# A change to a kernel

A Trainium2 kernel in raw Bass. Each change is traced through the code before it is run; then its result is given, and at the end why.

## The inputs

The reference program's inputs, by name, type and shape:

~~~text
x: float32 [2, 2048, 512]
ctx_1024: float32 [2, 77, 512]
L0_attn_Wz: float32 [4, 512, 128]
L0_attn_bz: float32 [4, 128]
L0_attn_Wh: float32 [4, 512, 128]
L0_attn_bh: float32 [4, 128]
L0_attn_Wg: float32 [512, 512]
L0_attn_bg: float32 [512]
L0_xattn_Wq: float32 [512, 512]
L0_xattn_bq: float32 [512]
L0_xattn_Wk: float32 [512, 512]
L0_xattn_bk: float32 [512]
L0_xattn_Wv: float32 [512, 512]
L0_xattn_bv: float32 [512]
L0_xattn_Wo: float32 [512, 512]
L0_xattn_bo: float32 [512]
L0_ffn_gate_W: float32 [512, 4]
L0_ffn_gate_b: float32 [4]
L0_ffn_W1: float32 [4, 512, 512]
L0_ffn_b1: float32 [4, 512]
L0_ffn_g1: float32 [4, 512]
L0_ffn_be1: float32 [4, 512]
L0_ffn_W2: float32 [4, 512, 512]
L0_ffn_b2: float32 [4, 512]
L0_ffn_g2: float32 [4, 512]
L0_ffn_be2: float32 [4, 512]
~~~

## The kernel

This version passes the check below. Parts that the changes do not touch are left out, as marked.

~~~python
from contextlib import ExitStack
import numpy as np
import concourse.bass as bass
from concourse import mybir
F32, F32R, I32 = mybir.dt.float32, mybir.dt.float32r, mybir.dt.int32
ACT = mybir.ActivationFunctionType
ALU = mybir.AluOpType
AX = mybir.AxisListType
P = 128
B, S, D = 2, 2048, 512
T = B * S
KC = D // P
CH = 512
TPC = CH // P
NCH = T // CH
NT = T // P
CPB = S // CH
NH, DH = 16, 32
HPG = P // DH
SK = 77
GK = HPG * SK
U = 3
UK = -(-GK // U)
NE = 4
EPS = 1e-5
NEG = -(2.0 ** 99)
NSLOT = 2 * T // P + NE - 1
# ... lines 28 to 36 left out
def need(engine, semaphore, value):
    if isinstance(value, int) and value <= 0:
        return
    engine.wait_ge(semaphore, value)
def need_alone(engine, semaphore, value, passed):
    need(engine, semaphore, value)
    engine.sem_inc(passed, 1)
def decoder_layer(nc, io, out, scratch_kind="Internal"):
    ctx = ExitStack()
    with ctx:
# ... lines 47 to 54 left out
        x1_d = dram("x1_rows", [T, D], F32)
        xf_d = dram("xf_rows", [T + P, D], F32)
        slots_d = dram("slot_table", [NE * REG, 2], I32)
        vb_d = dram("v_blocks", [B, 2 * KC * U, UK, P], F32)
        ws_d = dram("expert_parts", [2 * NE, P, 2, KC, D], F32)
        x_v = io["x"].rearrange("b (c j p) f -> (b c) p j f", j=TPC, p=P)
        x1_v = x1_d.rearrange("(c j p) f -> c p j f", j=TPC, p=P)
        xf_v = xf_d[0:T, :].rearrange("(n p) f -> n p f", p=P)
        out_v = out[0:T, :].rearrange("(n p) f -> n p f", p=P)
# ... lines 64 to 66 left out
        def r_at(kb, n):
            return R[:, int(kb * KB_):int(kb * KB_) + n]
        def f_at(kb, n):
            return F[:, int(kb * KB_):int(kb * KB_) + n]
        def w_at(kb):
            return r_at(kb, 2 * KC * D).rearrange("p (a k f) -> p a k f", a=2, k=KC)
# ... lines 73 to 77 left out
        w_stage = r_at(132, 2 * D).rearrange("p (a f) -> p a f", a=2)
        zeros_r = r_at(132, 4 * KB_)
        ctxT = r_at(100, 2 * KC * B * SK).rearrange("p (a k n) -> p a k n", a=2, k=KC)
        v_r = r_at(116, B * 2 * D).rearrange("p (b a f) -> p b a f", b=B, a=2)
        ring = f_at(0, 3 * TPC * D).rearrange("p (r j f) -> p r j f", r=3, j=TPC)
        xn = f_at(24, TPC * D).rearrange("p (j f) -> p j f", j=TPC)
        za = f_at(32, 2 * CH).rearrange("p (i t) -> p i t", i=2)
        zb = f_at(36, 2 * CH).rearrange("p (i t) -> p i t", i=2)
        hT = f_at(40, KC * CH).rearrange("p (m t) -> p m t", m=KC)
        gate = f_at(48, 2 * CH).rearrange("p (i t) -> p i t", i=2)
        ghT = f_at(52, KC * CH).rearrange("p (m t) -> p m t", m=KC)
        w_raw = f_at(60, 2 * D).rearrange("p (i f) -> p i f", i=2)
        raw = [f_at(24 + 8 * i, KC * D).rearrange("p (k f) -> p k f", k=KC) for i in range(5)]
        ctx_rows = f_at(8, B * D).rearrange("p (b f) -> p b f", b=B)
        v_rows = f_at(12, B * D).rearrange("p (b f) -> p b f", b=B)
        bv_rows = f_at(16, D)
        prow = f_at(20, P)[0:NROWS]
        tab0 = f_at(18, TABW * 2).bitcast(I32).rearrange("p (n w) -> p n w", w=2)
        x1T, qT, outT = (w_at(16 * i) for i in range(3))
        pT = r_at(100, 2 * U * CH).rearrange("p (a u t) -> p a u t", a=2, u=U)
        vblk = r_at(112, 2 * KC * U * P).rearrange("p (a m u f) -> p a m u f", a=2, m=KC, u=U)
        mask_r = r_at(124, CPB * GK).rearrange("p (s g) -> p s g", s=CPB)
        ident_r = r_at(130, P)
        x1n = xn
        pb = [f_at(32 + 5 * i, TPC * GK).rearrange("p (j g) -> p j g", j=TPC) for i in range(2)]
        xf = f_at(50, TPC * D).rearrange("p (j f) -> p j f", j=TPC)
        base = f_at(58, 2 * D).rearrange("p (i f) -> p i f", i=2)
        xfT = f_at(42, TPC * KC * P).rearrange("p (j k t) -> p j k t", j=TPC, k=KC)
        bo_rows = f_at(62, D)
        weights = r_at(0, 4 * NE * KC * D).rearrange("p (e w a k f) -> p e w a k f", e=NE, w=2, a=2, k=KC)
# ... lines 108 to 118 stand in the diff
        before = sb("before", [P, P], F32)
        ones = sb("ones", [P, P], F32)
        causal = sb("causal", [P, SK], F32)
        tie = sb("tie", [P, NE, NE], F32)
        region0 = sb("region0", [P, NE], F32)
        tok_i = sb("token_ints", [P, TPC], I32)
        tok = sb("tokens", [P, TPC], F32)
        half = sb("minus_half", [P, TPC], F32)
        gate_w = sb("gate_w", [P, KC, NE], F32)
        gate_b = sb("gate_b", [P, NE], F32)
        smax = sb("score_max", [P, TPC * HPG], F32)
        nmax = sb("score_shift", [P, 2, TPC * HPG], F32)
        ssum = sb("score_sum", [P, 2, TPC * HPG], F32)
        srec = sb("score_rec", [P, 2, TPC * HPG], F32)
        st3 = sb("ln3_stats", [P, TPC, 6], F32)
        mv3 = sb("ln3_mean_var", [P, TPC, 2], F32)
        ve3 = sb("ln3_var_eps", [P, TPC], F32)
        rs3 = sb("ln3_rstd", [P, TPC], F32)
        gs = sb("gate_scores", [P, TPC, NE], F32)
        gcmp = sb("gate_compare", [P, 2, TPC, NE, NE], F32)
        rank = sb("gate_rank", [P, TPC, NE], F32)
# ... lines 140 to 148 left out
        slot_ix = sb("slot_rows", [P, 2, TPC], I32)
        payload = sb("slot_payload", [P, TPC, 2, 2], I32)
        plan_e = sb("plan_experts", [P, NSLOT + 3], I32)
        plan_row = sb("plan_rows", [P, NSLOT], I32)
        plan_pair = sb("plan_pairs", [P, (NSLOT + 1) // 2], I32)
# ... lines 154 to 157 left out
        tile_int = sb("tile_ints", [P, EARLY], I32)
        total = sb("expert_totals", [P, NE], F32)
        total_i = sb("expert_total_ints", [P, NE], I32)
# ... lines 161 to 164 left out
        gix = [sb(f"gather_rows{i}", [P, 1], I32) for i in range(2)]
        six = [sb(f"scatter_rows{i}", [P, 1], I32) for i in range(2)]
# ... lines 167 to 178 left out
        mean2 = sb("ln2_mean", [P, NT], F32)
        ve2 = sb("ln2_var_eps", [P, NT], F32)
        rs2 = sb("ln2_rstd", [P, NT], F32)
# ... lines 182 to 187 left out
        g_bank = [ps[:, i, :] for i in (6, 7)]
        cx_bank, m1_bank, m2_bank = ([ps[:, i, :] for i in pair] for pair in ((2, 4), (3, 6), (1, 7)))
        ch_bank = ps[:, 5, :]
        (const_ready, prow_in, ptr_done, pcol_ready, ctx_in, wk_in, wv_in, wz_in, wh_in, wg_in, bv_in,
         w_hi, w_lo, ctxT_done, ctxT_hi, ctxT_lo, k_done, k_hi, k_lo, v_done, v_ready, v_hi, v_lo,
         zero_out, vb_out, kzero, pool_step, dve_passed, pool_passed) = sems(
            "const_ready prow_in ptr_done pcol_ready ctx_in wk_in wv_in wz_in wh_in wg_in bv_in "
            "w_hi w_lo ctxT_done ctxT_hi ctxT_lo k_done k_hi k_lo v_done v_ready v_hi v_lo "
            "zero_out vb_out kzero pool_step dve_passed pool_passed")
        (x_in, ln1_stat, ln1_aggr, ln1_eps, ln1_rstd, xn_ready, a_t_done, xnT_hi, a_t_read, z_done,
         h_done, z_ready, b_ready, a_ready, h_ready, carry_ready, hT_hi, hT_lo, g_done, gate_ready, gh_ready,
         x1_out, ln2_stat, ln2_aggr, ln2_eps, ln2_rstd, split_hi, split_lo, split_out) = sems(
            "x_in ln1_stat ln1_aggr ln1_eps ln1_rstd xn_ready a_t_done xnT_hi a_t_read z_done "
            "h_done z_ready b_ready a_ready h_ready carry_ready hT_hi hT_lo g_done gate_ready gh_ready "
            "x1_out ln2_stat ln2_aggr ln2_eps ln2_rstd split_hi split_lo split_out")
        (consts_done, tok_ready, gw_in, bo_in, x1_in, vb_in, mask_ready, x1n_ready, x1b_ready, b_t_done, x1T_hi, b_t_read,
         mm_done, mm_read, qT_hi, s_done, s_read, smax_ready, shift_ready, p_rec, p_ready, pT_hi, outT_hi,
         ln3_stat, ln3_aggr, ln3_eps, ln3_rstd, xf_ready, base_ready, gs_ready, route, route_exp,
         scattered, prefill_ready, prefill_out) = sems(
            "consts_done tok_ready gw_in bo_in x1_in vb_in mask_ready x1n_ready x1b_ready b_t_done x1T_hi b_t_read "
# ... lines 208 to 217 stand in the diff
        slots_in = [sem(f"slots_in{i}") for i in range(2)]
        gix_ready, six_ready = sems("gix_ready six_ready")
        gathered = [sem(f"gathered{i}") for i in range(2)]
        added = [sem(f"added{i}") for i in range(2)]
        split_in = [sem(f"split_in{i}") for i in range(2)]
        xf_out = [sem(f"xf_out{i}") for i in range(TPC)]
        base_out = [sem(f"base_out{i}") for i in range(2)]
        def t_group(c):
            return 0 if isinstance(c, int) and c == 0 else 8 * c - 4
        def tg_group(c):
            return 8 * (NCH - 1) + 4 if isinstance(c, int) and c == NCH - 1 else 8 * c + 8
        A_T_GROUPS = 8 * NCH
        T_ORDER = "p00 p01 p02 x0 x1 x2 x3 p10 p11 p12 xf0 xf1 p20 p21 p22 xf2 xf3 p30 p31 p32".split()
        MM_ORDER = "o0 o1 r o2 v0 o3 q0 v1 q1 q2 v2 q3 g v3".split()
        LEAD = {id(T_ORDER): "x0 x1 x2 x3".split(), id(MM_ORDER): "q0 q1 q2 q3".split()}
        TAIL = {id(T_ORDER): "xf0 xf1 xf2 xf3".split(), id(MM_ORDER): "o0 o1 r o2 o3 g t".split()}
        def groups_of(order, c):
            if isinstance(c, int) and not 0 <= c < NCH:
                return [(g, i % 2) for i, g in enumerate((LEAD if c < 0 else TAIL)[id(order)])]
            n = c if isinstance(c, int) else 2
            return [(g, i % 2) for i, g in enumerate(order) if not (
                n == 0 and (g[0] in "go" or g[:2] == "xf") or n < 2 and g == "r"
                or n == NCH - 1 and (g[0] == "q" or g in ("x0", "x1", "x2", "x3")))]
        def in_front(order, c):
            if isinstance(c, int):
# ... lines 243 to 246 left out
        def t_num(c, name):
            return in_front(T_ORDER, c) + index_in(T_ORDER, c, name)
# ... lines 249 to 252 left out
        def last_in_bank(order, c, name):
            before_c = c - 1 if isinstance(c, int) else 1 if len(groups_of(order, 1)) == len(order) else 2
            own = groups_of(order, c)
            at = index_in(order, c, name)
            older = [] if isinstance(c, int) and c < 0 else groups_of(order, before_c)
# ... lines 258 to 264 left out
        def slot3(c):
            return ring[:, (c + NCH) % 3] if isinstance(c, int) else ring[:, bass.ds((c + NCH) % 3, 1)].rearrange(
                "p r j f -> p (r j) f")
        def expert_at(engine, i):
            return engine.value_load(plan_e[0:1, bass.ds(i, 1)], min_val=0, max_val=NE - 1)
        def experts_around(engine, n):
            packed = engine.value_load(plan_pair[0:1, bass.ds(n, 1)], min_val=0, max_val=NE ** 6 - 1)
            return [packed % NE] + [packed // NE ** k % NE for k in range(1, 5)] + [packed // NE ** 5]
        def tiles_of(engine, tile):
            for i in range(4):
                around = [expert_at(engine, t) if t >= 0 else None for t in range(i - 2, i + 3)]
                tile(i // 2, i % 2, around, NSLOT - 1 - i)
            engine.wait_ge(plan_ready, 2)
            with engine.Fori(2, (NSLOT - 5) // 2) as n:
                around = experts_around(engine, n)
                for u in range(2):
                    tile(n, u, around[u:u + 5], NSLOT)
            for i in range(NSLOT - 5, NSLOT):
                if i % 2 == 0:
                    around = experts_around(engine, i // 2)
                tile(i // 2, i % 2, around[i % 2:i % 2 + 5], NSLOT - 1 - i)
# ... lines 286 to 289 left out
        def _(sp):
# ... lines 291 to 302 left out
            for slot, name, loaded in ((0, "L0_attn_Wz", wz_in), (1, "L0_attn_Wh", wh_in)):
                for n in range(KC):
                    sp.dma_start(raw[slot][:, :, n * P:(n + 1) * P],
                                 io[name][n].rearrange("(k p) f -> p k f", p=P)).then_inc(loaded, 16)
# ... lines 307 to 312 left out
            sp.dma_start(xf_d[T:T + P, :], zeros_r[:, 0:D].bitcast(F32)).then_inc(zero_out, 16)
            sp.dma_start(out[T:T + P, :], zeros_r[:, 0:D].bitcast(F32)).then_inc(zero_out, 16)
# ... lines 315 to 317 left out
            for b in range(B):
                for part in (HI, LO):
                    rows = vb_d[b, part * KC * U:(part + 1) * KC * U].rearrange("(m u) r f -> m (u r) f", m=KC)
# ... lines 321 to 340 left out
            def a_chunk(c, last=False):
                for n in range(4):
                    if n == 2 and not (isinstance(c, int) and c == 0):
                        a_store(c - 1, prefetch=not isinstance(c, int))
                    need(sp, split_lo, 4 * c + n - 1)
                    if n < 2 and isinstance(c, int) and c == 0:
# ... lines 347 to 350 left out
                    src = src[e, kc] if isinstance(c, int) else src[bass.ds(e, 1), bass.ds(kc, 1)].rearrange(
                        "a b p f -> p (a b f)")
                    sp.dma_start(w_raw[:, n % 2], src).then_inc(split_in[n % 2], 16)
                    if not (isinstance(c, int) and c == 0 and n == 0):
                        store_piece(c if n else c - 1, (n - 1) % 4, 4 * c + n)
            def store_piece(c, n, count):
# ... lines 357 to 359 left out
                dst = ws_d[e2, :, :, kc, :] if isinstance(c, int) else ws_d[
                    bass.ds(e2, 1), :, :, bass.ds(kc, 1), :].rearrange("m p a k f -> p (m a k) f")
                sp.dma_start(dst, w_stage[:, :, :].bitcast(F32)).then_inc(split_out, 16)
            def a_store(c, prefetch=True):
                need(sp, ln2_stat, 4 * (c + 1))
                x1 = ring[:, c % 3] if isinstance(c, int) else ring[:, bass.ds(c % 3, 1)].rearrange(
                    "p r j f -> p (r j) f")
                dst = x1_v[c] if isinstance(c, int) else x1_v[bass.ds(c, 1)].rearrange("c p j f -> p (c j) f")
                sp.dma_start(dst, x1).then_inc(x1_out, 16)
                sp.wait_ge(x1_out, 16 * (c + 1))
                if isinstance(c, int) and c >= NCH - 3:
                    sp.dma_start(x1, x1_v[c - (NCH - 3)]).then_inc(x1_in, 16)
                if prefetch:
                    sp.wait_ge(x_in, 16 * (c + 3))
                    src = x_v[c + 3] if isinstance(c, int) else x_v[bass.ds(c + 3, 1)].rearrange(
                        "c p j f -> p (c j) f")
                    sp.dma_start(x1, src).then_inc(x_in, 16)
            a_chunk(0)
            with sp.Fori(1, NCH - 2) as c:
                a_chunk(c)
            a_chunk(NCH - 2)
            a_chunk(NCH - 1)
            store_piece(NCH - 1, 3, 4 * NCH)
            a_store(NCH - 1, prefetch=False)
            def load_v(c):
                need(sp, mm_done, mm_num(c - 1, "v3") + 1 if not (isinstance(c, int) and c == 0) else 0)
                b = c // CPB
# ... lines 387 to 401 stand in the diff
                    store_rows(c - 1)
                    if load:
                        sp.wait_ge(x1_in, 16 * (c + 2))
                        src = x1_v[c + 2] if isinstance(c, int) else x1_v[bass.ds(c + 2, 1)].rearrange(
                            "c p j f -> p (c j) f")
                        sp.dma_start(slot3(c + 2), src).then_inc(x1_in, 16)
            sp.wait_ge(w_lo, 7)
            sp.wait_ge(g_done, KC * NCH)
            sp.dma_start(bo_rows, io["L0_xattn_bo"].partition_broadcast(P)).then_inc(bo_in, 16)
            b_chunk(0, first=True)
            b_chunk(1)
            with sp.Fori(2, NCH - 2) as c:
                b_chunk(c)
            b_chunk(NCH - 2, load=False)
            load_v(NCH - 1)
            def load_expert(s):
# ... lines 418 to 426 stand in the diff
            load_expert(3)
            load_rows(b1_rows, "L0_ffn_b1")
            load_rows(g2_rows, "L0_ffn_g2")
            store_rows(NCH - 2)
            load_rows(b2_rows, "L0_ffn_b2")
            sp.wait_ge(s_done, 2 * KC * NCH)
# ... lines 433 to 450 stand in the diff
                need(sp, slots_in[u], 16 * n)
                sp.dma_start(tile_slots[:, bass.ds(i, 1), :].rearrange("p i w -> p (i w)"),
# ... lines 453 to 461 stand in the diff
            sp.wait_ge(plan_ready, 2)
            sp.wait_ge(scattered, 16 * 2 * NT)
            with sp.Fori(EARLY // 2, NSLOT // 2) as n:
                for u in range(2):
                    load_slots(n, u)
            load_slots(NSLOT // 2, 0)
        @block.tensor
        def _(pe):
            def product(dst, terms, n_k, stationary, moving):
                last = None
                for t, (a, b) in enumerate(terms):
                    for k in range(n_k):
                        last = nc.tensor.matmul(dst, stationary(a, k), moving(b, k), start=(t == 0 and k == 0),
                                                stop=(t == len(terms) - 1 and k == n_k - 1))
                return last
            pe.wait_ge(const_ready, 1)
            pe.wait_ge(prow_in, 16 * 7)
            nc.tensor.transpose(g_bank[0][:, 0:NROWS], prow[:, :], ident[0:NROWS, 0:NROWS]).then_inc(ptr_done, 1)
            pe.wait_ge(ctx_in, 16)
            for half_k in range(2):
# ... lines 482 to 576 left out
            def x1_to_features(c, at, ks):
                for k in ks:
# ... lines 579 to 584 left out
                    last.then_inc(b_t_done, 1)
            def queries(c, at, m):
                mm_free(at, f"q{m}")
                pe.wait_ge(b_t_read, t_num(c - 1, "x3") + 1)
                product(mb(at, f"q{m}"), TERMS, KC, lambda a, k: wq[:, a, k, m * P:(m + 1) * P],
                        lambda a, k: x1T[:, a, k, :]).then_inc(mm_done, 1)
            def scores(c, m, tiles):
# ... lines 592 to 595 left out
                for j in tiles:
                    for t, (a, a2) in enumerate(TERMS):
                        keys = kblk[:, a2, b, m, :] if isinstance(b, int) else kblk[:, a2, bass.ds(b, 1), m, :].rearrange(
# ... lines 599 to 601 left out
                    if j == 0:
                        s = c % CPB
                        last = nc.tensor.matmul(
                            s_banks[:, j, :], ident_r, mask_r[:, s, :] if isinstance(s, int) else
                            mask_r[:, bass.ds(s, 1), :].rearrange("p s g -> p (s g)"), start=False, stop=True)
                last.then_inc(s_done, 1)
            def probs_to_keys(c, m, parts):
                for u in parts:
# ... lines 610 to 616 left out
                    last.then_inc(b_t_done, 1)
            def attend(c, m):
                mm_free(c, f"v{m}")
                pe.wait_ge(vb_in, 16 * (c + 1))
                pe.wait_ge(pT_hi, 12 * c + U * (m + 1))
                for t, (a, a2) in enumerate(((HI, HI), (LO, HI), (HI, LO))):
                    if a2 == LO:
                        pe.wait_ge(b_t_read, t_num(c, f"p{m}{U - 1}") + 1)
                    for u in range(U):
                        n = min(UK, GK - u * UK)
                        last = nc.tensor.matmul(mb(c, f"v{m}"), vblk[0:n, a, m, u, :], pT[0:n, a2, u, :],
                                                start=(t == 0 and u == 0), stop=(t == len(TERMS) - 1 and u == U - 1))
# ... lines 629 to 637 left out
            def xf_to_features(c, at, j):
                t_free(at, f"xf{j}")
                pe.wait_ge(xf_ready, 4 * c + j + 1)
                for k in range(KC):
                    last = nc.tensor.transpose(tb(at, f"xf{j}")[:, k * P:(k + 1) * P], xf[:, j, k * P:(k + 1) * P],
                                               ident[:, :])
                last.then_inc(b_t_done, 1)
            def gate_scores(at, tiles=range(TPC)):
                if tiles[0] == 0:
                    mm_free(at, "g")
                for j in tiles:
                    pe.wait_ge(b_t_read, t_num(at, f"xf{j}") + 1)
# ... lines 650 to 654 left out
            def positions(c, at, name, totals=False):
                mm_free(at, name)
                pe.wait_ge(route, NROUTE * c + ROUTE_COUNTED)
                dst = mb(at, name)[:, 0:TPC * NE]
                nc.tensor.matmul(dst, before[:, :], sel[:, :, :].rearrange("p j e -> p (j e)"), start=True, stop=False)
                last = nc.tensor.matmul(dst, ones[:, :], counts[:, 0:TPC, :].rearrange("p j e -> p (j e)"),
# ... lines 661 to 754 left out
            def expert_product(dst, e, w, stationary, ready=None):
                for t, (a, a2) in enumerate(TERMS):
                    if a == LO and ready is not None:
                        pe.wait_ge(*ready)
                    for k in range(KC):
                        last = nc.tensor.matmul(
                            dst, stationary[:, a, k, :],
                            weights[:, bass.ds(e, 1), w, a2, k, :].rearrange("p e f -> p (e f)"),
                            start=(t == 0 and k == 0), stop=(t == len(TERMS) - 1 and k == KC - 1))
                return last
            def rows_in(n, u):
                i = 2 * n + u
                pe.wait_ge(gathered[u], 16 * (n + 1))
                need(pe, cx_lo, i - 1)
                for k in range(KC):
                    last = nc.tensor.transpose(cx_bank[u][:, k * P:(k + 1) * P], xg[u][:, k * P:(k + 1) * P], ident[:, :])
                last.then_inc(cx_done, 1)
            def first_product(i, u, e):
                pe.wait_ge(experts_ready, e + 1)
                pe.wait_ge(cx_lo, i + 1)
                need(pe, u1_ready, i - 1)
                expert_product(m1_bank[u], e, 0, xT).then_inc(m1_done, 1)
            def hidden_in(i, u):
                pe.wait_ge(n1_ready, i + 1)
                need(pe, relu_done, KC * i)
                for k in range(KC):
                    last = nc.tensor.transpose(ch_bank[:, k * P:(k + 1) * P], n1[u][:, k * P:(k + 1) * P], ident[:, :])
                last.then_inc(ch_done, 1)
# ... lines 783 to 794 left out
            pe.wait_ge(plan_ready, 1)
            pe.wait_ge(s_read, TPC * HPG * KC * NCH)
            pe.wait_ge(mm_read, mm_num(NCH, "t") + 1)
            pe.wait_ge(b_t_read, t_num(NCH, "xf3") + 1)
# ... lines 799 to 805 left out
        def _(act):
            def hi_part(dst, src):
                return nc.scalar.activation(dst, src, ACT.Copy)
# ... lines 809 to 812 left out
            for dst, src, loaded, count in ((wk, raw[3], wk_in, 16), (wv, raw[4], wv_in, 16)):
                act.wait_ge(loaded, count)
                hi_part(dst[:, HI], src).then_inc(w_hi, 1)
# ... lines 816 to 829 left out
            for dst, src, loaded, count in ((wh, raw[1], wh_in, 64), (wg, raw[2], wg_in, 16)):
                act.wait_ge(loaded, count)
                hi_part(dst[:, HI], src).then_inc(w_hi, 1)
# ... lines 833 to 866 left out
            for dst, src, loaded, used, count in ((wq, raw[3], wk_in, k_done, KC), (wo, raw[4], wv_in, v_done, B)):
                act.wait_ge(loaded, 32)
                act.wait_ge(used, count)
                hi_part(dst[:, HI], src).then_inc(w_hi, 1)
# ... lines 871 to 875 left out
            def x1_hi(c, ks):
                for k in ks:
                    act.wait_ge(b_t_done, t_num(c - 1, f"x{k}") + 1)
# ... lines 879 to 883 left out
            def exp_scores(c, m, tiles):
                for half_j in sorted({j // 2 for j in tiles if j % 2 == 0}):
                    act.wait_ge(shift_ready, 2 * (4 * c + m) + half_j + 1)
                if tiles[0] == 0:
                    need(act, p_rec, 4 * c + m - 1)
                    if m >= 2:
                        act.wait_ge(b_t_done, t_num(c, f"p{m - 2}{U - 1}") + 1)
                    elif not (isinstance(c, int) and c == 0):
                        act.wait_ge(b_t_done, t_num(c - 1, f"p{m + 2}{U - 1}") + 1)
# ... lines 893 to 898 left out
            def pT_hi_part(c, m, parts):
                for u in parts:
                    n = min(UK, GK - u * UK)
                    act.wait_ge(b_t_done, t_num(c, f"p{m}{u}") + 1)
# ... lines 903 to 976 left out
            def rows_hi(i, u):
                act.wait_ge(cx_done, i + 1)
                need(act, m1_done, i)
                hi_part(xT[:, HI].rearrange("p k t -> p (k t)"), cx_bank[u]).then_inc(cx_hi, 1)
            def hidden(i, e):
                act.wait_ge(ch_done, i + 1)
                need(act, hl_ready, i)
                for k in range(KC):
                    at = slice(k * P, (k + 1) * P)
                    nc.scalar.activation(hf[:, at], ch_bank[:, at], ACT.Relu,
                                         scale=pcol[:, bass.ds(e * KC + (ROW_G1 + k), 1)],
                                         bias=pcol[:, bass.ds(e * KC + (ROW_BE1 + k), 1)]).then_inc(relu_done, 1)
                need(act, m2_done, i)
                act.wait_ge(relu_done, KC * (i + 1))
                hi_part(hTc[:, HI].rearrange("p k t -> p (k t)"), hf).then_inc(hh_ready, 1)
            def weigh_rows(n, u):
# ... lines 993 to 995 left out
                nc.scalar.activation(y2[u], z2, ACT.Copy, scale=tile_slots[:, bass.ds(2 * n + u, 1), 1].bitcast(F32)).then_inc(y2_ready, 1)
            def c_tile(n, u, experts, after):
                i = 2 * n + u
                hidden(i, experts[2])
                if not (isinstance(i, int) and i < 2):
# ... lines 1001 to 1003 left out
            act.wait_ge(plan_ready, 1)
# ... lines 1005 to 1007 left out
            for i in (NSLOT - 2, NSLOT - 1):
                weigh_rows(i // 2, i % 2)
        @block.vector
        def _(dve):
            V = nc.vector
            def lo_part(dst, src, hi):
                return V.tensor_tensor(dst, src, hi.bitcast(F32), ALU.subtract)
# ... lines 1015 to 1024 left out
            for i, (dst, src) in enumerate(((wk, raw[3]), (wv, raw[4]))):
                dve.wait_ge(w_hi, i + 1)
                lo_part(dst[:, LO], src, dst[:, HI]).then_inc(w_lo, 1)
# ... lines 1028 to 1038 left out
            def xr(c, j):
                return ring[:, c % 3, j] if isinstance(c, int) else ring[:, bass.ds(c % 3, 1), j].rearrange(
# ... lines 1041 to 1052 left out
            def ln1_apply(c):
                dve.wait_ge(ln1_rstd, c + 1)
                need(dve, a_t_done, t_group(c - 1) + 4 if not (isinstance(c, int) and c == 0) else 0)
# ... lines 1056 to 1065 left out
            def carry_at(c, m, n):
                at = c + c // CPB + n
                return carry[:, m, at:at + 1] if isinstance(at, int) else carry[:, m, bass.ds(at, 1)]
# ... lines 1069 to 1092 left out
            def ln2_means(c):
# ... lines 1094 to 1097 left out
                t = bass.ds(4 * c, 4)
# ... lines 1099 to 1144 left out
            def w_low(n, dst, src):
                dve.wait_ge(w_hi, n)
                lo_part(dst[:, LO], src, dst[:, HI]).then_inc(w_lo, 1)
# ... lines 1148 to 1155 left out
            for i, (dst, src) in enumerate(((wq, raw[3]), (wo, raw[4]))):
                dve.wait_ge(w_hi, i + 6)
                lo_part(dst[:, LO], src, dst[:, HI]).then_inc(w_lo, 1)
# ... lines 1159 to 1168 left out
            def x1_rows_n(c):
                dve.wait_ge(x1_in, 16 * (c + 1))
                dve.wait_ge(ln2_rstd, c + 1)
                if not (isinstance(c, int) and c == 0):
                    dve.wait_ge(b_t_done, t_num(c - 2, "x3") + 1)
                for j in range(TPC):
                    t = 4 * c + j
                    V.tensor_scalar(x1n[:, j, :], slot3(c)[:, j, :], mean2[:, bass.ds(t, 1)], rs2[:, bass.ds(t, 1)],
# ... lines 1177 to 1201 left out
            def pT_lo_part(c, m, parts):
                for u in parts:
                    n = min(UK, GK - u * UK)
                    dve.wait_ge(pT_hi, 12 * c + U * m + u + 1)
# ... lines 1206 to 1209 left out
            def x2_rows(c, at, j):
                t = 4 * c + j
                dve.wait_ge(mm_done, mm_num(at, f"o{j}") + 1)
                dve.wait_ge(x1b_ready, t + 1)
# ... lines 1214 to 1216 left out
            def ln3_pair(c, i):
                need_alone(dve, ln3_stat, 4 * c + 2 * i + 2, dve_passed)
                need_alone(dve, xf_ready, 4 * (c - 1) + 2 * i + 2, dve_passed)
# ... lines 1220 to 1223 left out
            def ln3_apply(c, at, j):
                dve.wait_ge(ln3_rstd, 2 * c + j // 2 + 1)
                need(dve, xf_out[j], 16 * c)
                need(dve, base_ready, 4 * (c - 1) + j + 1)
                if not (isinstance(at, int) and at == 1):
                    dve.wait_ge(b_t_done, t_num(at - 1, f"xf{j}") + 1)
                V.tensor_scalar(xf[:, j, :], slot3(c)[:, j, :], mv3[:, j, 0:1], rs3[:, j:j + 1],
                                ALU.subtract, ALU.mult).then_inc(xf_ready, 1)
            def xf_features(c, at, j):
                dve.wait_ge(b_t_done, t_num(at, f"xf{j}") + 1)
                V.tensor_copy(xfT[:, j].rearrange("p k t -> p (k t)"), tb(at, f"xf{j}")).then_inc(b_t_read, 1)
# ... lines 1235 to 1301 left out
            class Plan:
                n = 0
                def __call__(self, instruction):
                    self.n += 1
                    instruction.then_inc(plan, 1)
                    dve.wait_ge(plan, self.n)
# ... lines 1308 to 1336 left out
            def plan_early():
# ... lines 1338 to 1343 left out
                dve.sem_inc(plan_ready, 1)
            def plan_late():
                expert_tiles(P - 1)
                plan_step(V.tensor_tensor(tiles[:, :], tiles[:, :], taken[:, :], ALU.subtract))
                plan_tiles(EARLY, NSLOT - EARLY, taken)
            def pack_plan():
                plan_step(V.memset(plan_e[:, NSLOT:], 0))
                pairs = plan_pair[:, 1:(NSLOT + 1) // 2]
                behind = NSLOT - 2
# ... lines 1353 to 1356 left out
                dve.sem_inc(plan_ready, 1)
# ... lines 1358 to 1478 left out
            def row_of(rows, e):
                return rows[:, bass.ds(e, 1), :].rearrange("p e f -> p (e f)")
            def rows_lo(i, u):
                dve.wait_ge(cx_hi, i + 1)
                lo_part(xT[:, LO].rearrange("p k t -> p (k t)"), cx_bank[u], xT[:, HI].rearrange("p k t -> p (k t)")).then_inc(
                    cx_lo, 1)
# ... lines 1485 to 1493 left out
            def hidden_rows(i, u, e):
                need(dve, n1_ready, i)
                dve.wait_ge(m1_done, i + 1)
                V.tensor_tensor(u1, m1_bank[u], row_of(b1_rows, e), ALU.add).then_inc(u1_ready, 1)
            def hidden_norm(i, u):
                dve.wait_ge(c1_rstd, i + 1)
                need(dve, ch_done, i - 1)
                V.tensor_scalar(n1[u], u1, c_mv[:, 0, 0:1], c_rs[:, 0:1], ALU.subtract, ALU.mult).then_inc(n1_ready, 1)
# ... lines 1502 to 1508 left out
            def out_norm(i, e):
# ... lines 1510 to 1512 left out
                V.scalar_tensor_tensor(z2, v2, c_rs[:, 1:2], row_of(be2_rows, e), ALU.mult,
                                       ALU.add).then_inc(z2_ready, 1)
            def c_tile(n, u, experts, after):
                i = 2 * n + u
                last = (n if u else n - 1), 1 - u
                early = i if isinstance(i, int) else 2
                if after >= 1:
                    statistics(i + 1, 0, u1, u1_ready, c1_stat)
                    moments(i + 1, 0, c1_stat, c1_aggr)
                if early >= 1:
                    out_rows(*last, experts[1])
                if after >= 1:
                    add_eps(i + 1, 0, c1_aggr, c1_eps)
                if early >= 2:
                    out_norm(i - 2, experts[0])
                if early >= 1:
                    statistics(i - 1, 1, u2[1 - u], u2_ready, c2_stat)
                if after >= 1:
                    hidden_norm(i + 1, 1 - u)
                if early >= 1:
                    moments(i - 1, 1, c2_stat, c2_aggr)
                if after >= 2:
                    hidden_rows(i + 2, u, experts[4])
                if early >= 1:
                    add_eps(i - 1, 1, c2_aggr, c2_eps)
                if after >= 3:
# ... lines 1539 to 1545 stand in the diff
            rows_lo(0, 0)
            plan_late()
            hidden_rows(0, 0, expert_at(dve, 0))
            rows_lo(1, 1)
            statistics(0, 0, u1, u1_ready, c1_stat)
            moments(0, 0, c1_stat, c1_aggr)
            add_eps(0, 0, c1_aggr, c1_eps)
            hidden_norm(0, 0)
# ... lines 1554 to 1559 stand in the diff
            out_rows(i // 2, i % 2, e)
            out_norm(i - 1, expert_at(dve, i - 1))
            statistics(i, 1, u2[i % 2], u2_ready, c2_stat)
            moments(i, 1, c2_stat, c2_aggr)
            add_eps(i, 1, c2_aggr, c2_eps)
            out_scale(i // 2, i % 2, e)
            out_norm(i, e)
        @block.gpsimd
        def _(pool):
            G = nc.gpsimd
            G.memset(half[:, :], -0.5)
            G.memset(causal[:, :], 0.0)
            G.memset(before[:, :], 1.0)
            G.memset(ones[:, :], 1.0)
            G.memset(tie[:, :, :], 0.0)
            for e in range(NE):
                G.memset(region0[:, e:e + 1], float(e * REG))
            G.iota(tok_i[:, :], pattern=[[P, TPC]], base=0, channel_multiplier=1)
            G.iota(tile_int[:, :], pattern=[[1, EARLY]], base=0, channel_multiplier=0)
            G.iota(tab0[:, :, 0], pattern=[[1, TABW]], base=0, channel_multiplier=TABW)
            G.memset(ident[:, :], 0.0).then_inc(pool_step, 1)
            pool.wait_ge(pool_step, 1)
            G.affine_select(out=ident[:, :], in_=ident[:, :], compare_op=ALU.not_equal, fill=1.0, base=0,
# ... lines 1583 to 1585 left out
            G.affine_select(out=causal[:, :], in_=causal[:, :], compare_op=ALU.is_ge, fill=NEG, base=0,
                            pattern=[[-1, SK]], channel_multiplier=1)
            G.affine_select(out=before[:, :], in_=before[:, :], compare_op=ALU.is_gt, fill=0.0, base=0,
# ... lines 1589 to 1593 left out
            def ln2_pow(c):
                t = bass.ds(4 * c, 4)
# ... lines 1596 to 1605 left out
            def add_bo(c):
                for j in range(TPC):
                    need_alone(pool, x1n_ready, 4 * c + j + 1, pool_passed)
                    G.tensor_tensor(slot3(c)[:, j, :], slot3(c)[:, j, :], bo_rows, ALU.add).then_inc(x1b_ready, 1)
            def normalise(c, m):
                pool.wait_ge(p_rec, 4 * c + m + 1)
                p3 = pb[m % 2].rearrange("p j (h s) -> p (j h) s", h=HPG)
                G.tensor_tensor(p3, p3, srec[:, m % 2, :].unsqueeze(2).to_broadcast([P, TPC * HPG, SK]),
                                ALU.mult).then_inc(p_ready, 1)
            def ln3_pow(c, i):
                pool.wait_ge(ln3_eps, 2 * c + i + 1)
                need(pool, xf_ready, 4 * (c - 1) + 2 * i + 2)
                pair = slice(2 * i, 2 * i + 2)
                G.tensor_tensor(rs3[:, pair], ve3[:, pair], half[:, 0:2], ALU.pow).then_inc(ln3_rstd, 1)
            def base_row(c, j):
                t = 4 * c + j
                need(pool, base_out[j % 2], 16 * (2 * c + j // 2))
                need_alone(pool, xf_ready, t + 1, pool_passed)
                G.tensor_tensor(base[:, j % 2, :], slot3(c)[:, j, :], xf[:, j, :], ALU.add).then_inc(base_ready, 1)
            def scatter(c, j):
                need_alone(pool, route, NROUTE * (c + 1), pool_passed)
                for k in range(2):
                    G.indirect_dma_start(slots_d, bass.IndirectOffsetOnAxis(slot_ix[:, k, j:j + 1], 0),
                                         payload[:, j, k, :], None).then_inc(scattered, 16)
            def b_turn(c, back=True, back3=True, ahead=True):
                normalise(c, 0)
                if back3:
                    scatter(c - 3, 0)
                    scatter(c - 3, 1)
# ... lines 1635 to 1637 left out
                if back3:
                    scatter(c - 3, 2)
                    scatter(c - 3, 3)
                if back:
                    ln3_pow(c - 1, 1)
                    base_row(c - 1, 0)
                    base_row(c - 1, 1)
                normalise(c, 2)
                if ahead:
                    add_bo(c + 1)
                if back:
                    base_row(c - 1, 2)
                    base_row(c - 1, 3)
                normalise(c, 3)
            pool.wait_ge(bo_in, 16)
            add_bo(0)
            pool.wait_ge(prefill_out, 16)
            b_turn(0, back=False, back3=False)
            b_turn(1, back3=False)
            b_turn(2, back3=False)
            with pool.Fori(3, NCH - 1) as c:
                b_turn(c)
            b_turn(NCH - 1, ahead=False)
            for j in range(TPC):
# ... lines 1662 to 1671 stand in the diff
                need(pool, gathered[u], 16 * n)
                need_alone(pool, slots_in[u], 16 * (n + 1), pool_passed)
                G.tensor_copy(gix[u][:, :], tile_slots[:, bass.ds(i, 1), 0]).then_inc(gix_ready, 1)
# ... lines 1675 to 1680 stand in the diff
                need_alone(pool, slots_in[u], 16 * (n + 1), pool_passed)
                G.tensor_copy(six[u][:, :], tile_slots[:, bass.ds(i, 1), 0]).then_inc(six_ready, 1)
                need(pool, added[1 - u], 16 * (n + u))
                need(pool, y2_ready, i + 1)
                need_alone(pool, six_ready, i + 1, pool_passed)
                G.indirect_dma_start(out, bass.IndirectOffsetOnAxis(six[u][:, 0:1], 0), y2[u], None,
                                     compute_op=ALU.add).then_inc(added[u], 16)
            def rstd(i, which, eps, done):
                pool.wait_ge(eps, i + 1)
                G.tensor_tensor(c_rs[:, which:which + 1], c_ve[:, which:which + 1], half[:, 0:1],
                                ALU.pow).then_inc(done, 1)
            def hidden_lo(i):
                pool.wait_ge(hh_ready, i + 1)
                G.tensor_tensor(hTc[:, LO].rearrange("p k t -> p (k t)"), hf,
                                hTc[:, HI].rearrange("p k t -> p (k t)").bitcast(F32), ALU.subtract).then_inc(hl_ready, 1)
            def c_tile(n, u, experts, after):
                i = 2 * n + u
                early = i if isinstance(i, int) else 2
                if early == 0:
                    hidden_lo(i)
                if after >= 1:
                    rstd(i + 1, 0, c1_eps, c1_rstd)
                if early:
                    hidden_lo(i)
                if early >= 2:
                    add_out(n - 1, u)
                if after >= 5:
# ... lines 1708 to 1719 stand in the diff
            scatter(NCH - 1, 1)
            gather(1, 1)
            scatter(NCH - 1, 2)
            gather(2, 0)
            scatter(NCH - 1, 3)
# ... lines 1725 to 1731 stand in the diff
            add_out((NSLOT - 1) // 2, (NSLOT - 1) % 2)
            pool.wait_ge(added[0], 16 * ((NSLOT + 1) // 2))
            pool.wait_ge(added[1], 16 * (NSLOT // 2))
def kernel(**inputs):
    import concourse.bacc as bacc
    from concourse.bass_utils import run_bass_kernel_spmd
    nc = bacc.Bacc("TRN2", target_bir_lowering=False, num_devices=1)
    arrays = {f"in_{name}": np.ascontiguousarray(array) for name, array in inputs.items()}
    io = {name: nc.dram_tensor(f"in_{name}", arrays[f"in_{name}"].shape, mybir.dt.from_np(arrays[f"in_{name}"].dtype),
                               kind="ExternalInput").ap() for name in inputs}
    out = nc.dram_tensor("out", [T + P, D], F32, kind="ExternalOutput").ap()
    decoder_layer(nc, io, out)
    result = run_bass_kernel_spmd(nc, [arrays], core_ids=[0]).results[0]["out"]
    return result[:T].reshape(B, S, D)
~~~

## The check

Each version is built for the chip and then run in the instruction-level simulator with its race detector on. The run must end, and the outputs must be finite and agree with the reference within bounds. A version can fail by a data race, a semaphore race, a deadlock, NaN or inf, wrong values, a read of memory that it has not written, or a refusal by the build. The simulator fills memory that was never written with NaN and refuses most reads of bytes that still belong to an earlier tile. The race detector takes semaphore waits and drains, with what follows from them, as order. Queue order serves between TensorE's matmuls and transposes, except in the row-tile case below; on another engine it does not order a compute instruction's write after an earlier compute instruction's read, whatever the distance. It also counts as data races, when nothing orders them, two engines on one PSUM bank and 32-partition quadrant, reads included; two matmuls from different row tiles of one tiling mode into one bank and quadrant; and two Pool instructions in which different Q7 cores both read or both write the same 16 partitions, the cores being counted from each operand's start partition. A wait on an engine's compute instruction covers its earlier compute instructions. Most reads of SBUF or PSUM bytes last written under another tensor's name are refused, padding included.

## Change 1, to the kernel above

~~~diff
--- before.py
+++ after.py
@@ -108,11 +108,11 @@
         xT = r_at(128, 2 * KC * P).rearrange("p (a k t) -> p a k t", a=2, k=KC)
         hTc = r_at(132, 2 * KC * P).rearrange("p (a k t) -> p a k t", a=2, k=KC)
         b1_rows, b2_rows, g2_rows, be2_rows = (f_at(kb, NE * D).rearrange("p (e f) -> p e f", e=NE)
-                                               for kb in (8, 16, 24, 32))
-        tile_slots = f_at(0, 2 * NSLOT).bitcast(I32).rearrange("p (i w) -> p i w", w=2)
+                                               for kb in (8, 16, 24, 0))
+        tile_slots = f_at(32, 2 * NSLOT).bitcast(I32).rearrange("p (i w) -> p i w", w=2)
         xg = [f_at(kb, D) for kb in (62, 40)]
         u1, hf, v2, z2 = (f_at(kb, D) for kb in (42, 46, 50, 52))
-        n1 = [f_at(kb, D) for kb in (2, 44)]
+        n1 = [f_at(kb, D) for kb in (34, 44)]
         u2 = [f_at(kb, D) for kb in (48, 58)]
         y2 = [f_at(kb, D) for kb in (54, 56)]
         ident = sb("ident", [P, P], F32)
@@ -208,10 +208,10 @@
             "mm_done mm_read qT_hi s_done s_read smax_ready shift_ready p_rec p_ready pT_hi outT_hi "
             "ln3_stat ln3_aggr ln3_eps ln3_rstd xf_ready base_ready gs_ready route route_exp "
             "scattered prefill_ready prefill_out")
-        (p1_in, plan, plan_ready, experts_ready, cx_done, cx_hi, cx_lo, m1_done, u1_ready, ch_done, relu_done,
+        (moe_rows_in, be2_in, plan, plan_ready, experts_ready, cx_done, cx_hi, cx_lo, m1_done, u1_ready, ch_done, relu_done,
          hh_ready, hl_ready, m2_done, u2_ready, c1_stat, c1_aggr, c1_eps, c1_rstd, n1_ready, c2_stat, c2_aggr, c2_eps,
          c2_rstd, v2_ready, z2_ready, y2_ready) = sems(
-            "p1_in plan plan_ready experts_ready cx_done cx_hi cx_lo m1_done u1_ready ch_done relu_done "
+            "moe_rows_in be2_in plan plan_ready experts_ready cx_done cx_hi cx_lo m1_done u1_ready ch_done relu_done "
             "hh_ready hl_ready m2_done u2_ready c1_stat c1_aggr c1_eps c1_rstd n1_ready c2_stat c2_aggr c2_eps "
             "c2_rstd v2_ready z2_ready y2_ready")
         w_in = [sem(f"w_in{i}") for i in range(2 * NE)]
@@ -387,15 +387,20 @@
                 src = vb_d[b] if isinstance(b, int) else vb_d[bass.ds(b, 1)].rearrange("b g r f -> (b g) r f")
                 sp.dma_start(vblk[0:UK].rearrange("p a m u f -> p (a m u) f").bitcast(F32),
                              src.rearrange("g r f -> r g f")).then_inc(vb_in, 16)
+            def store_xf(c, j):
+                t = 4 * c + j
+                need(sp, xf_ready, t + 1)
+                sp.dma_start(xf_v[t] if isinstance(t, int) else xf_v[bass.ds(t, 1)].rearrange("n p f -> p (n f)"),
+                             xf[:, j]).then_inc(xf_out[j], 16)
+            def store_base(c, j):
+                t = 4 * c + j
+                need(sp, base_ready, t + 1)
+                sp.dma_start(out_v[t] if isinstance(t, int) else out_v[bass.ds(t, 1)].rearrange("n p f -> p (n f)"),
+                             base[:, j % 2]).then_inc(base_out[j % 2], 16)
             def store_rows(c):
                 for j in range(TPC):
-                    t = 4 * c + j
-                    need(sp, xf_ready, t + 1)
-                    sp.dma_start(xf_v[t] if isinstance(t, int) else xf_v[bass.ds(t, 1)].rearrange("n p f -> p (n f)"),
-                                 xf[:, j]).then_inc(xf_out[j], 16)
-                    need(sp, base_ready, t + 1)
-                    sp.dma_start(out_v[t] if isinstance(t, int) else out_v[bass.ds(t, 1)].rearrange("n p f -> p (n f)"),
-                                 base[:, j % 2]).then_inc(base_out[j % 2], 16)
+                    store_xf(c, j)
+                    store_base(c, j)
             def b_chunk(c, first=False, load=True):
                 load_v(c)
                 if not first:
@@ -418,9 +423,9 @@
                 e, w = s // 2, s % 2
                 sp.dma_start(weights[:, e, w].rearrange("p a k f -> p (a k f)").bitcast(F32),
                              ws_d[s].rearrange("p a k f -> p (a k f)")).then_inc(w_in[s], 16)
-            def load_rows(dst, name):
+            def load_rows(dst, name, loaded=moe_rows_in):
                 sp.dma_start(dst, io[name].rearrange("e f -> (e f)").partition_broadcast(P).rearrange(
-                    "p (e f) -> p e f", e=NE)).then_inc(p1_in, 16)
+                    "p (e f) -> p e f", e=NE)).then_inc(loaded, 16)
             sp.wait_ge(split_out, 16 * 4 * NCH)
             sp.wait_ge(mm_done, mm_num(NCH - 2, "q3") + 1)
             load_expert(0)
@@ -433,18 +438,12 @@
             load_expert(1)
             load_expert(5)
             sp.wait_ge(b_t_done, t_num(NCH - 1, f"p3{U - 1}") + 1)
-            load_rows(be2_rows, "L0_ffn_be2")
             sp.wait_ge(mm_done, mm_num(NCH - 1, "v3") + 1)
             load_expert(6)
             load_expert(7)
             sp.wait_ge(mm_done, mm_num(NCH, "o3") + 1)
             load_expert(2)
             load_expert(4)
-            store_rows(NCH - 1)
-            for e in range(NE):
-                sp.wait_ge(w_in[2 * e], 16)
-                sp.wait_ge(w_in[2 * e + 1], 16)
-                sp.sem_inc(experts_ready, 1)
             def load_slots(n, u):
                 i = 2 * n + u
                 row = sp.value_load(plan_row[0:1, bass.ds(i, 1)], min_val=0, max_val=NE * REG - P)
@@ -453,9 +452,17 @@
                              slots_d[bass.ds(row, P), :]).then_inc(slots_in[u], 16)
             sp.wait_ge(plan_ready, 1)
             sp.wait_ge(scattered, 16 * 2 * TPC * EARLY_CH)
-            sp.wait_ge(base_ready, NT)
             for u in range(2):
                 load_slots(0, u)
+            for j in range(TPC):
+                store_xf(NCH - 1, j)
+            for j in range(TPC):
+                store_base(NCH - 1, j)
+            load_rows(be2_rows, "L0_ffn_be2", be2_in)
+            for e in range(NE):
+                sp.wait_ge(w_in[2 * e], 16)
+                sp.wait_ge(w_in[2 * e + 1], 16)
+                sp.sem_inc(experts_ready, 1)
             with sp.Fori(1, EARLY // 2) as n:
                 for u in range(2):
                     load_slots(n, u)
@@ -1539,7 +1546,7 @@
                     rows_lo(i + 3, 1 - u)
                 if early >= 1:
                     out_scale(*last, experts[1])
-            dve.wait_ge(p1_in, 16 * 4)
+            dve.wait_ge(moe_rows_in, 16 * 3)
             for j in range(TPC):
                 dve.wait_ge(xf_out[j], 16 * NCH)
             dve.wait_ge(base_ready, NT)
@@ -1554,6 +1561,7 @@
             pack_plan()
             hidden_rows(1, 1, expert_at(dve, 1))
             rows_lo(2, 0)
+            dve.wait_ge(be2_in, 16)
             tiles_of(dve, c_tile)
             i = NSLOT - 1
             e = expert_at(dve, i)
@@ -1662,10 +1670,6 @@
                 scatter(NCH - 3, j)
             for i in range(2):
                 ln3_pow(NCH - 1, i)
-            for j in range(TPC):
-                scatter(NCH - 2, j)
-            for j in range(TPC):
-                base_row(NCH - 1, j)
             def gather(n, u):
                 i = 2 * n + u
                 need(pool, cx_done, i - 1)
@@ -1675,6 +1679,16 @@
                 need_alone(pool, gix_ready, i + 1, pool_passed)
                 G.indirect_dma_start(xg[u], None, xf_d, bass.IndirectOffsetOnAxis(gix[u][:, 0:1], 0)).then_inc(
                     gathered[u], 16)
+            pool.wait_ge(b_t_done, t_num(NCH - 1, f"p3{U - 1}") + 1)
+            pool.wait_ge(x1b_ready, NT)
+            for j in range(TPC):
+                scatter(NCH - 2, j)
+            for j in range(TPC):
+                pool.wait_ge(xf_out[j], 16 * NCH)
+            gather(0, 0)
+            gather(0, 1)
+            for j in range(TPC):
+                base_row(NCH - 1, j)
             def add_out(n, u):
                 i = 2 * n + u
                 need(pool, added[u], 16 * n)
@@ -1708,12 +1722,6 @@
                     gather(n + 2 + u, 1 - u)
                 if early >= 1:
                     rstd(i - 1, 1, c2_eps, c2_rstd)
-            pool.wait_ge(b_t_done, t_num(NCH - 1, f"p3{U - 1}") + 1)
-            pool.wait_ge(x1b_ready, NT)
-            for j in range(TPC):
-                pool.wait_ge(xf_out[j], 16 * NCH)
-            gather(0, 0)
-            gather(0, 1)
             scatter(NCH - 1, 0)
             rstd(0, 0, c1_eps, c1_rstd)
             gather(1, 0)
@@ -1725,7 +1733,6 @@
             for i in range(2):
                 pool.wait_ge(base_out[i], 16 * NT // 2)
             pool.wait_ge(zero_out, 160)
-            pool.wait_ge(p1_in, 16 * 4)
             tiles_of(pool, c_tile)
             add_out((NSLOT - 2) // 2, (NSLOT - 2) % 2)
             rstd(NSLOT - 1, 1, c2_eps, c2_rstd)
~~~

### Trace

1. Hunks in diff order.
 - Layout: `be2_rows` moves F 32 to 0 KB, `tile_slots` 0 to 32, `n1[0]` 2 to 34.
 - Semaphores: `p1_in` becomes `moe_rows_in` and `be2_in`.
 - SP: `store_rows` is split into `store_xf` and `store_base`; `load_rows` gains `loaded`.
 - SP: the `be2_rows` load leaves its place after the `p3` wait.
 - SP tail: now `plan_ready`, `scattered`, two `load_slots`, four `store_xf`, four `store_base`, be2, then `experts_ready`. The wait `base_ready, NT` is dropped.
 - Vector: `moe_rows_in, 48` replaces `p1_in, 64`; `be2_in, 16` comes before `tiles_of`.
 - Pool: `scatter(NCH - 2)`, the `xf_out` waits and `gather(0, *)` now precede `base_row(NCH - 1)`; the `p1_in` wait goes.

2. Sizes. T = 4096, NCH = 8, NT = 32, NSLOT = 67. `tile_slots` is 134 words, 536 bytes, from 32 KB. `n1[0]` is 2 KB, 34 to 36. `be2_rows` is 4*512 words, 8 KB, 0 to 8. `n1[1]` at 44, `xg[1]` at 40 and `b1_rows` at 8 are clear of them. All are views of F, so the tensor name does not change.

3. Is 32 KB free when SP issues `load_slots(0, 0)`? The former owner is `pb[0]`, 4928 bytes from 32, used for m = 0 and 2. SP still passes `sp.wait_ge(b_t_done, t_num(NCH - 1, f"p3{U - 1}") + 1)`, although the load beneath it is gone. That transpose follows the p2 transposes on TensorE, and the chain behind them is `p_ready` from Pool and `p_rec` before it. Every use of `pb[0]` is therefore over before the slot rows land.

4. `n1[0]` at 34 is written by Vector in `hidden_norm(0, 0)`. Vector no longer waits for the be2 load, which used to stand behind the p3 wait, so is p2 still ordered before it? `hidden_rows(0, 0, ...)` waits for `m1_done, 1`. The matmul behind it comes after `rows_in` on TensorE, which comes after all attention transposes. A wait on an engine's compute instruction covers its earlier compute instructions, so that write is ordered.

5. `be2_rows` at 0 to 8 takes ring slot 0. Chunk 7 has slot (7 + 8) % 3 = 0, and its last reader is `base_row(7, j)` on Pool. SP issues be2 after `store_base(7, 3)`, whose `need(sp, base_ready, t + 1)` is 32. All four adds have then completed, and the Vector work on that slot precedes `xf_ready`, which each add awaited. Nothing else at 0 to 4 KB belongs to the tile phase any more. No overlap in time remains.

6. Who reads be2? Only `out_norm`, first for i = 2 inside `tiles_of`. `dve.wait_ge(be2_in, 16)` stands before it, and one DMA supplies the full 16. The other three loads make 48 on `moe_rows_in`; the waited total needs all of them.

7. Does the new SP order make a cycle? SP waits for `plan_ready, 1` and `scattered, 16 * 2 * TPC * EARLY_CH` before storing chunk 7. EARLY_CH is in left-out lines. In the passing code `scatter(7, 0)` followed `gather(0, 0)`, which needs `slots_in`, so EARLY_CH is at most 7. Scatters 0 to 6 are all issued before Pool's `xf_out` waits in the new code. The new gather then needs `slots_in` 16, from loads that SP issues first, and `xf_out[j]` 128, from `store_xf(7, j)`.

8. `store_xf(7, j)` needs `xf_ready` 29 to 32. `ln3_apply(7, j)` needs `ln3_pow(7)`, still earlier on Pool, `xf_out[j]` 112 and `base_ready` 25 to 28, all from chunk 6. None needs `base_row(7)`. The call of `plan_early` is in left-out lines; it sits before the tile-phase waits on `base_ready, NT`, because the printed lines from there on do not contain it.

9. After the gathers Pool runs `base_row(7)`. j = 0 needs `base_out[0]` 224, which is 14 stores, complete with chunk 6. j = 2 needs 240, so `store_base(7, 0)` must land; SP is waiting there with `base_ready` 29. SP does its four x stores first, and these do not depend on base rows. j = 3 likewise needs `store_base(7, 1)`. The sequence advances to 32.

10. `scatter(6)` now sits behind `b_t_done` for p32 of chunk 7 and `x1b_ready, NT`. Could p32(7) need scatter(6)? Its input is `normalise(7, 3)`, earlier on Pool; the r group in chunk 7 is for an older chunk. Routing of chunk 7, which would reuse the slot buffers, needs scores from xf transposes after p3(7). No loop back appears. `x1b_ready` is incremented by Pool's own `add_bo`, already issued.

11. Semaphore sharing. `scattered` is one count for many DMAs, and the Trainium skill's DMA page warns that later completions can fill an earlier wait. With scatter(7) still behind `gather(0, 0)`, hence behind SP's wait, the set of increments that can meet it is the same as before. `base_out` keeps its alternation: store (7, 2) needs `base_ready` 31, whose add waited for (7, 0).

12. Early gather targets. `xg[0]` at 62 covers `bo_rows`, closed by `x1b_ready, NT`. `xg[1]` at 40 covers the end of `pb[1]`, closed by the p3 wait. Reading `xf_d` comes after all four `xf_out[j]` at 128. Gathers from `xf_d` already stood before Pool's `zero_out` wait; the lines that order the zeroed pad rows are left out.

13. Waits lost. SP's `load_slots` no longer follows the `w_in` waits, but `first_product` has `experts_ready, e + 1`. `u2[1]` at 58 overlaps `base[0]`; does its write follow the last base store? Pool waits for both `base_out` at 256 before `tiles_of`, then runs `hidden_lo`, whose `hl_ready` feeds the second product. The m2 wait lines of `out_rows` are left out, but this path is untouched. `v2`, `z2` and `y2` over `xf` stand behind Vector's `xf_out` and `base_ready` waits.

14. Pool's lost `p1_in` wait protected no row that Pool reads: its printed tile work uses `hf`, `hTc`, `c_rs`, `y2` and `tile_slots`. The first tile on Pool, `rstd(0, 0)`, waits for `c1_eps`, which leads to `m1_done` and `experts_ready`. SP raises that after `store_base(7, 3)`, already freed by step 9. A middle load, n = 2, still waits `slots_in[u]` 32, and the last, i = 66, stays in bounds.

15. Build matters. One semaphore more leaves the printed names near 150. `moe_rows_in` exists when the default argument is evaluated. The moved operations use the same engines and operand kinds.

16. Weighing. No fault was met. The riskiest new access is the be2 load over ring slot 0, closed by `need(sp, base_ready, t + 1)` at 32 in `store_base(7, 3)`. Next is the reordered SP and Pool handshake, which step 9 runs to its end. What remains is the unseen position of `plan_early` and value of EARLY_CH. The forecast is a pass.

Verdict before the run: it passes the check (chance of passing: 84 in 100).

### Result

The version passed the check.

## Why change 1 passed

A near version deadlocked:

~~~text
DeadlockException: Deadlock detected!
simulate(): machine quiescent with 14 timeline(s) still parked — deadlock:
  Core 0: SP waits for PL, PL waits for SP.
  The program has branches, so an instruction said to be still to come may never run.
  Core 0: SP is stuck at I-501 (DMACopy, kernel.py:397): base_ready (Sem186) is 28 and must be >= 29. PL I-10840 (TensorTensor, kernel.py:1624) would add 1, but comes 12 instructions after I-10821, where PL is stuck; 3 more instructions would add to it.
[cut]
~~~

From that version to this one:

~~~diff
--- before.py
+++ after.py
@@ -388,13 +388,18 @@
                 sp.dma_start(vblk[0:UK].rearrange("p a m u f -> p (a m u) f").bitcast(F32),
                              src.rearrange("g r f -> r g f")).then_inc(vb_in, 16)
+            def store_xf(c, j):
+                t = 4 * c + j
+                need(sp, xf_ready, t + 1)
+                sp.dma_start(xf_v[t] if isinstance(t, int) else xf_v[bass.ds(t, 1)].rearrange("n p f -> p (n f)"),
+                             xf[:, j]).then_inc(xf_out[j], 16)
+            def store_base(c, j):
+                t = 4 * c + j
+                need(sp, base_ready, t + 1)
+                sp.dma_start(out_v[t] if isinstance(t, int) else out_v[bass.ds(t, 1)].rearrange("n p f -> p (n f)"),
+                             base[:, j % 2]).then_inc(base_out[j % 2], 16)
             def store_rows(c):
                 for j in range(TPC):
-                    t = 4 * c + j
-                    need(sp, xf_ready, t + 1)
-                    sp.dma_start(xf_v[t] if isinstance(t, int) else xf_v[bass.ds(t, 1)].rearrange("n p f -> p (n f)"),
-                                 xf[:, j]).then_inc(xf_out[j], 16)
-                    need(sp, base_ready, t + 1)
-                    sp.dma_start(out_v[t] if isinstance(t, int) else out_v[bass.ds(t, 1)].rearrange("n p f -> p (n f)"),
-                                 base[:, j % 2]).then_inc(base_out[j % 2], 16)
+                    store_xf(c, j)
+                    store_base(c, j)
             def b_chunk(c, first=False, load=True):
                 load_v(c)
@@ -450,5 +455,8 @@
             for u in range(2):
                 load_slots(0, u)
-            store_rows(NCH - 1)
+            for j in range(TPC):
+                store_xf(NCH - 1, j)
+            for j in range(TPC):
+                store_base(NCH - 1, j)
             load_rows(be2_rows, "L0_ffn_be2", be2_in)
             for e in range(NE):
~~~

The riskiest point is the handshake at chunk 7 (`NCH - 1`). Pool now runs `pool.wait_ge(xf_out[j], 16 * NCH)` for all four j, then two gathers, and only then `base_row(NCH - 1, j)`. All four x stores must therefore be issued before SP waits for any base row of that chunk. The split loops do this: `store_xf` for j = 0 to 3 needs only `xf_ready` 29 to 32, and `store_base` follows.

The near version called `store_rows(NCH - 1)`, which alternates. After the x store of j = 0, SP sat at `need(sp, base_ready, t + 1)` with t = 28. The message shows this: `base_ready` is 28 and must be >= 29, and the add that would raise it, I-10840, lies behind I-10821, where Pool is stuck. I-10821 is likely the wait on `xf_out[1]`; the message does not name its semaphore. The x store of j = 1 stood behind SP's wait, which closes the cycle.

The deciding rule comes from the code and the message: each engine holds its later instructions behind a wait. For chunks before the last, the alternating `store_rows` remains safe, because `base_row` there has no such `xf_out` waits in front.

On a chip. No chip run of this version is shown, and a pass in the simulator leaves that open.

The trace in hindsight. The forecast was right. Step 9 decided it: "SP does its four x stores first, and these do not depend on base rows", with step 8 showing that `xf_ready` 29 to 32 needs only base rows up to 28. Recounted and holding: 536 and 4928 bytes, slot 0 for chunk 7, `base_out` 224 and 240, and 145 printed semaphores against "near 150". Steps 7 (`EARLY_CH`), 8 (`plan_early`), 10 (routing), 12 (pad rows) and 13 (the `m2` wait) rested partly on left-out lines. The pass settles these doubts for the simulator, including whether `plan_ready` can rise before the last stores.

To carry over. When one engine's waits for a group of stores move ahead of the work that another group of stores needs, check that the storing engine issues the whole first group before its first wait on the second. A loop that alternates the two can deadlock.
